# A change to a kernel

A Trainium2 kernel in raw Bass. Each change is traced through the code before it is run; then its result is given, and at the end why.

## The inputs

From the reference program:

~~~python
kernel_name = 'mk_xattn_ffn_d2_seqx_r4_5405a5'
~~~

The reference program's inputs, by name, type and shape:

~~~text
x: float32 [16, 100, 512]
ctx_512: float32 [16, 361, 128]
L0_xattn_Wq: float32 [2048, 512]
L0_xattn_w_kc_q: float32 [16, 128, 384]
L0_xattn_w_kc_kv: float32 [16, 128, 128]
L0_xattn_W_qr: float32 [16, 384, 64]
L0_xattn_W_kr: float32 [16, 128, 64]
L0_xattn_Wo: float32 [512, 2048]
L0_ffn_w_gate_up: float32 [4096, 512]
L0_ffn_w_proj: float32 [512, 2048]
L1_xattn_Wq: float32 [512, 512]
L1_xattn_Wkv_expand: float32 [1024, 128]
L1_xattn_Wout: float32 [512, 512]
L1_ffn_gate_weight: float32 [32, 512]
L1_ffn_gate_up_proj: float32 [32, 384, 512]
L1_ffn_down_proj: float32 [32, 512, 192]
L1_ffn_layer_alpha: float32 []
~~~

## The kernel

This version passes the check below. Parts that the changes do not touch are left out, as marked.

~~~python
from contextlib import ExitStack
import numpy as np
import concourse.bass as bass
from concourse import mybir
ALU = mybir.AluOpType
ACT = mybir.ActivationFunctionType
AX = mybir.AxisListType.X
F32 = mybir.dt.float32
F16 = mybir.dt.float16
BF16 = mybir.dt.bfloat16
P = 128
BATCH, SEQ, DIM = 16, 100, 512
TOK = BATCH * SEQ
KT = DIM // P
CB = 4
CH = CB * SEQ
NCH = BATCH // CB
# ... lines 18 to 23 left out
QG = 64
# ... lines 25 to 30 left out
class Steps:
    def __init__(self, core, name, per=1, depth=0):
        self.sem, self.per, self.depth = core.sem(name), per, depth
    def start(self, engine):
        engine.sem_inc(self.sem, self.per * self.depth)
    def after(self, n, part=None):
        return n * self.per + self.depth * self.per + (self.per if part is None else part)
    def room(self, n):
        return n * self.per + self.per
class Slots:
    def __init__(self, core, name, slots, per, depth=0):
# ... lines 42 to 47 left out
class Core:
# ... lines 49 to 54 left out
    def banks(self, ctx, name, n, dt=F32):
        return [ctx.enter_context(self.nc.psum_tensor(f"{name}{i}", [P, 512], dt)) for i in range(n)]
def constants(core, pool):
    nc, made = core.nc, core.made
# ... lines 59 to 85 left out
class LayerNorm:
    def __init__(self, core, ctx, tag, group, banks=2):
        self.core, self.group, self.nb = core, group, banks
# ... lines 89 to 95 left out
        self.ps = core.banks(ctx, f"{tag}_ps", banks)
# ... lines 97 to 100 left out
    def statistics(self, dve, g):
        nc, st = self.core.nc, self.st
        mean_sum, diff, m2, mean, d2, var, std, r0, q, rstd = (self.t[:, k, :] for k in range(10))
        steps = [0]
        def done(ins):
            steps[0] += 1
            ins.then_inc(self.small.sem, 1)
            dve.wait_ge(self.small.sem, self.small.after(g, steps[0]))
        for j in range(self.group):
            row = self.core.x_rows[:, bass.ds(g * self.group + j, 1), :].rearrange("p b f -> p (b f)")
            nc.vector.bn_stats(st[:, j, :], row).then_inc(self.stat.sem, 1)
        dve.wait_ge(self.stat.sem, self.stat.after(g))
        done(nc.vector.tensor_tensor(mean_sum, st[:, :, 1], st[:, :, 4], ALU.add))
        done(nc.vector.tensor_tensor(diff, st[:, :, 1], st[:, :, 4], ALU.subtract))
        done(nc.vector.tensor_tensor(m2, st[:, :, 2], st[:, :, 5], ALU.add))
        done(nc.vector.tensor_scalar(mean, mean_sum, 0.5, None, ALU.mult))
        done(nc.vector.tensor_tensor(d2, diff, diff, ALU.mult))
        done(nc.vector.scalar_tensor_tensor(var, d2, DIM / 4.0, m2, ALU.mult, ALU.add))
        done(nc.vector.tensor_scalar(var, var, 1.0 / DIM, LN_EPS, ALU.mult, ALU.add))
        dve.wait_ge(self.rooted.sem, self.rooted.after(g))
        done(nc.vector.reciprocal(r0, std))
        done(nc.vector.tensor_tensor(q, r0, r0, ALU.mult))
        done(nc.vector.tensor_tensor(q, q, var, ALU.mult))
        done(nc.vector.tensor_scalar(q, q, -0.5, 1.5, ALU.mult, ALU.add))
        done(nc.vector.tensor_tensor(rstd, r0, q, ALU.mult))
    def root(self, act, g):
        act.wait_ge(self.small.sem, self.small.after(g, 7))
        self.core.nc.scalar.activation(self.t[:, 6, :], self.t[:, 5, :], ACT.Sqrt).then_inc(self.rooted.sem, 1)
    def norm(self, dve, b, p, j):
        dve.wait_ge(self.turned.sem, self.turned.room(b))
        row = self.core.x_rows[:, bass.ds(b, 1), :].rearrange("p b f -> p (b f)")
        self.core.nc.vector.tensor_scalar(self.h[:, p, :], row, self.t[:, 3, bass.ds(j, 1)],
                                          self.t[:, 9, bass.ds(j, 1)], ALU.subtract, ALU.mult
                                          ).then_inc(self.normed.sem, 1)
    def turn(self, pe, b, p):
        pe.wait_ge(self.normed.sem, self.normed.after(b))
        pe.wait_ge(self.lo.sem, self.lo.room(b))
        for k in range(KT):
            last = self.core.nc.tensor.transpose(self.ps[p % self.nb][:, k * SEQ:(k + 1) * SEQ],
                                                 self.h[:, p, k * P:(k + 1) * P], self.core.ident[0:SEQ, 0:SEQ])
        last.then_inc(self.turned.sem, 1)
    def high(self, act, b, p):
        act.wait_ge(self.turned.sem, self.turned.after(b))
        self.core.nc.scalar.activation(self.cols(self.core.hT_hi, b), self.sums(p), ACT.Copy).then_inc(self.hi.sem, 1)
    def low(self, dve, b, p):
        dve.wait_ge(self.hi.sem, self.hi.after(b))
        self.core.nc.vector.tensor_tensor(self.cols(self.core.hT_lo, b), self.sums(p), self.cols(self.core.hT_hi, b),
                                          ALU.subtract).then_inc(self.lo.sem, 1)
    def start_pe(self, pe):
        self.turned.start(pe)
    def start_dve(self, dve):
        self.lo.start(dve)
def layer_norm(core, tag):
    with ExitStack() as ctx:
        ln = LayerNorm(core, ctx, tag, BATCH)
        with core.nc.Block() as block:
            @block.vector
            def _(dve):
                ln.start_dve(dve)
                ln.statistics(dve, 0)
                ln.norm(dve, 0, 0, 0)
                with dve.Fori(0, BATCH // 2 - 1) as i:
                    ln.norm(dve, i * 2 + 1, 1, i * 2 + 1)
                    ln.low(dve, i * 2, 0)
                    ln.norm(dve, i * 2 + 2, 0, i * 2 + 2)
                    ln.low(dve, i * 2 + 1, 1)
                ln.norm(dve, BATCH - 1, 1, BATCH - 1)
                ln.low(dve, BATCH - 2, 0)
                ln.low(dve, BATCH - 1, 1)
            @block.tensor
            def _(pe):
                ln.start_pe(pe)
                with pe.Fori(0, BATCH // 2) as i:
                    for p in range(2):
                        ln.turn(pe, i * 2 + p, p)
            @block.scalar
            def _(act):
                ln.root(act, 0)
                with act.Fori(0, BATCH // 2) as i:
                    for p in range(2):
                        ln.high(act, i * 2 + p, p)
def prepare(core, w):
# ... lines 183 to 192 left out
    w_in = Slots(core, "head_weights_in", 2, per=80)
# ... lines 194 to 196 left out
    with ExitStack() as ctx:
# ... lines 198 to 212 left out
        ln = LayerNorm(core, ctx, "ln0", BATCH)
# ... lines 214 to 224 left out
        with nc.Block() as block:
# ... lines 226 to 232 left out
                    sp.dma_start(kv[0:KEYT[2], p, 2, :], w["ctx"][b, 2 * P:KEYS, :]).then_inc(kv_in[p].sem, 16)
# ... lines 234 to 360 left out
            def _(dve):
# ... lines 362 to 385 left out
                nc.vector.scalar_tensor_tensor(core.kr_lo[:, :, :], kr[:, :, :], KR_SCALE, core.kr_hi[:, :, :],
                                               ALU.mult, ALU.subtract).then_inc(kr_lo, 1)
# ... lines 388 to 395 left out
def attention0(core):
# ... lines 397 to 413 left out
    with ExitStack() as ctx:
# ... lines 415 to 428 left out
        with nc.Block() as block:
# ... lines 430 to 439 left out
            def _(pe):
# ... lines 441 to 476 left out
                def turn(c, s, u):
                    if u == 0:
                        pe.wait_ge(weighed.sem, weighed.after(c * STEPS + s))
                    pe.wait_ge(p_free.sem, p_free.after(c * STEPS + s - 1, u + 1))
                    for hh in range(4):
                        last = nc.tensor.transpose(pb[u][0:KEYT[u], hh * SEQ:(hh + 1) * SEQ],
                                                   pr[:, s % 3, hh, u * P:u * P + KEYT[u]],
                                                   core.ident[0:SEQ, 0:SEQ])
                    last.then_inc(p_turned.sem, 1)
# ... lines 486 to 537 left out
            def _(act):
# ... lines 539 to 546 left out
                def probs_hi(c, s, u):
                    act.wait_ge(p_turned.sem, p_turned.after(c * STEPS + s, u + 1))
                    nc.scalar.activation(pT[0:KEYT[u], s % 2, 0, u, :], pb[u][0:KEYT[u], 0:CH],
                                         ACT.Copy).then_inc(p_hi.sem, 1)
# ... lines 551 to 556 left out
                with act.Fori(0, NCH) as c:
                    for hp in range(HP + 1):
# ... lines 559 to 562 left out
                        if hp >= 1:
                            act.wait_ge(qp_sum.sem, qp_sum.after(c * HP + hp - 1))
                            q = (hp - 1) % 2
                            nc.scalar.activation(qp[:, 0, 2 * hp - 2:2 * hp, :], sbank[:, 2 * q:2 * q + 2, 0:CH],
                                                 ACT.Copy, scale=1.0 / QP_DOWN).then_inc(qp_hi.sem, 1)
# ... lines 568 to 579 left out
                    for m in range(KT):
                        act.wait_ge(o_sum.sem, o_sum.after(c * KT + m))
                        nc.scalar.activation(oT[:, m % 2, :], ob[m % 2][:, 0:CH], ACT.Copy).then_inc(o_copied.sem, 1)
# ... lines 583 to 593 left out
            def _(dve):
# ... lines 595 to 604 left out
                def probs_lo(c, s, u):
                    dve.wait_ge(p_hi.sem, p_hi.after(c * STEPS + s, u + 1))
                    nc.vector.tensor_tensor(pT[0:KEYT[u], s % 2, 1, u, :], pb[u][0:KEYT[u], 0:CH],
                                            pT[0:KEYT[u], s % 2, 0, u, :], ALU.subtract).then_inc(p_free.sem, 1)
                def context_lo(c, s):
                    bi, g = divmod(s, GROUPS)
                    dve.wait_ge(ctx_hi.sem, ctx_hi.after(c * STEPS + s))
                    nc.vector.tensor_tensor(cT[:, 1, 4 * g:4 * g + 4, bi * SEQ:(bi + 1) * SEQ],
                                            ob[1][:, 0:CH].rearrange("p (h s) -> p h s", h=4),
                                            cT[:, 0, 4 * g:4 * g + 4, bi * SEQ:(bi + 1) * SEQ],
                                            ALU.subtract).then_inc(ctx_lo.sem, 1)
                with dve.Fori(0, NCH) as c:
                    for hp in range(HP + 1):
# ... lines 618 to 622 left out
                        if hp >= 1:
                            dve.wait_ge(qp_hi.sem, qp_hi.after(c * HP + hp - 1))
                            q = (hp - 1) % 2
                            nc.vector.scalar_tensor_tensor(qp[:, 1, 2 * hp - 2:2 * hp, :],
                                                           sbank[:, 2 * q:2 * q + 2, 0:CH], 1.0 / QP_DOWN,
                                                           qp[:, 0, 2 * hp - 2:2 * hp, :], ALU.mult, ALU.subtract
# ... lines 629 to 644 left out
                    for m in range(KT):
                        dve.wait_ge(o_turned.sem, o_turned.after(c * KT + m))
                        rows = x[:, bass.ds(c * CB, CB), m * P:(m + 1) * P]
                        nc.vector.scalar_tensor_tensor(rows, tb[m % 2][0:SEQ, :].rearrange("p (b f) -> p b f", b=CB),
                                                       1.0 / N_SCALE, rows, ALU.mult, ALU.add
# ... lines 650 to 658 stand in the diff
    stepped, final = Steps(core, "tern_step"), Steps(core, "tern_final", depth=D)
    with ExitStack() as ctx:
        w = core.sb(ctx, "tern_w", [P, D, DIM], F32)
        b = core.sb(ctx, "tern_b", [P, D, DIM], BF16)
        a = core.sb(ctx, "tern_a", [P, D, DIM], BF16)
        g = core.sb(ctx, "tern_g", [P, D, DIM], BF16)
        s = core.sb(ctx, "tern_s", [P, D, DIM], BF16)
# ... lines 666 to 746 stand in the diff
    gu = Steps(core, "gate_up_sum", depth=0)
    gated, act_hi = Steps(core, "gated"), Steps(core, "hidden_hi", depth=2)
    made, lo = Steps(core, "hidden_product", depth=2), Steps(core, "hidden_lo", depth=2)
    summed, squared = Steps(core, "square_sum"), Steps(core, "squared", depth=2)
# ... lines 751 to 757 stand in the diff
        sq = core.sb(ctx, "sq", [P, CH], F32)
        tot = core.sb(ctx, "sq_tot", [P, 2, CH], F32)
# ... lines 760 to 769 stand in the diff
        with nc.Block() as block:
            @block.tensor
            def _(pe):
                def up(c, t):
                    n = c * HT + t
                    pe.wait_ge(made.sem, made.room(n))
                    for ps, mt in ((g_ps[t % 2], t), (u_ps[t % 2], HT + t)):
                        for k in range(KT):
                            for a in (core.hT_hi, core.hT_lo):
                                last = nc.tensor.matmul(ps[:, 0:CH], weights(mt, k), a[:, k, bass.ds(c * CH, CH)],
# ... lines 780 to 782 left out
                def squares(c):
                    pe.wait_ge(summed.sem, summed.after(c * HT + HT - 1))
                    pe.wait_ge(added.sem, added.after(c * KT - 1))
                    for bi in range(CB):
                        last = nc.tensor.matmul(r_ps[0][0:SEQ, bi:bi + 1], tot[:, 1, bi * SEQ:(bi + 1) * SEQ],
                                                core.ones[:, :], start=True, stop=True)
                    last.then_inc(sq_turned.sem, 1)
                def down(c, m):
                    pe.wait_ge(lo.sem, lo.after(c * HT + HT - 1))
                    pe.wait_ge(d_copied.sem, d_copied.room(c * KT + m))
                    for k in range(HT):
                        for a in range(2):
                            last = nc.tensor.matmul(d_ps[m % 2][:, 0:CH],
                                                    core.wt[:, 2 * KT * HT // 4 + k, m * P:(m + 1) * P], hh[:, a, k, :],
                                                    start=(k == 0 and a == 0), stop=(k == HT - 1 and a == 1))
                    last.then_inc(d_sum.sem, 1)
                def rows(c, m):
                    pe.wait_ge(d_copied.sem, d_copied.after(c * KT + m))
                    pe.wait_ge(added.sem, added.room(c * KT + m))
# ... lines 802 to 813 stand in the diff
                        if m == 0:
# ... lines 815 to 820 stand in the diff
                act_hi.start(act)
                def gate(c, t):
                    n = c * HT + t
                    act.wait_ge(gu.sem, gu.after(n))
                    act.wait_ge(made.sem, made.room(n))
                    nc.scalar.activation(sg[:, t % 2, :], g_ps[t % 2][:, 0:CH], ACT.Silu).then_inc(gated.sem, 1)
# ... lines 827 to 844 stand in the diff
                with pool.Fori(0, NCH) as c:
                    for t in range(HT):
                        n = c * HT + t
                        pool.wait_ge(made.sem, made.after(n))
# ... lines 849 to 853 left out
                        if t:
                            nc.gpsimd.tensor_tensor(tot[:, 1, :], tot[:, 1, :], sq[:, :], ALU.add
                                                    ).then_inc(summed.sem, 1)
                        else:
                            pool.sem_inc(summed.sem, 1)
                        pool.wait_ge(summed.sem, summed.after(n))
            @block.vector
            def _(dve):
                made.start(dve)
                lo.start(dve)
                added.start(dve)
                sq_free.start(dve)
                def product(c, t):
                    n = c * HT + t
                    dve.wait_ge(gated.sem, gated.after(n))
                    dve.wait_ge(act_hi.sem, act_hi.room(n))
                    dve.wait_ge(squared.sem, squared.room(n))
                    dve.wait_ge(lo.sem, lo.room(n))
                    nc.vector.scalar_tensor_tensor(hf[:, t % 2, :], sg[:, t % 2, :], H_SCALE, u_ps[t % 2][:, 0:CH],
                                                   ALU.mult, ALU.mult).then_inc(made.sem, 1)
                def low(c, t):
                    dve.wait_ge(act_hi.sem, act_hi.after(c * HT + t))
                    nc.vector.tensor_tensor(hh[:, 1, t, :], hf[:, t % 2, :], hh[:, 0, t, :], ALU.subtract
                                            ).then_inc(lo.sem, 1)
                def inverse(c):
# ... lines 879 to 883 left out
                    v, root, y, z = (r[:, j, :] for j in range(4))
                    dve.wait_ge(sq_turned.sem, sq_turned.after(c))
                    done(nc.vector.tensor_scalar(v, r_ps[0][0:SEQ, 0:CB], 1.0 / (HID * H_SCALE ** 2), RMS_EPS,
                                                 ALU.mult, ALU.add))
                    dve.sem_inc(sq_free.sem, 1)
                    dve.wait_ge(rooted.sem, rooted.after(c))
                    done(nc.vector.reciprocal(y, root))
                    done(nc.vector.tensor_tensor(z, y, y, ALU.mult))
# ... lines 892 to 911 stand in the diff
    nc = core.nc
    x = core.x_rows
    w_in, w_hi, w_lo = core.sem("w1_in"), core.sem("w1_hi"), core.sem("w1_lo")
    lat_in = core.sem("lat_in")
    j_sum, j_hi = Steps(core, "proj_sum"), Steps(core, "proj_hi")
    scored, peak = Steps(core, "scored1"), Steps(core, "peak1")
    shifted, powered = Steps(core, "shifted1", depth=1), Steps(core, "exp1")
    totalled, inverse, weighed = Steps(core, "total1"), Steps(core, "inverse1"), Steps(core, "weighed1")
    turned, p_hi = Steps(core, "turned1", per=4), Steps(core, "p1_hi", per=4)
    pv, a_hi, a_lo = Steps(core, "pv1", depth=CB + 1), Steps(core, "a1_hi"), Steps(core, "a1_lo", depth=1)
    o_sum, o_copied, o_turned = Steps(core, "o1_sum"), Steps(core, "o1_copied", depth=2), Steps(core, "o1_turned")
    t_free = Steps(core, "turn1_taken", depth=2)
# ... lines 924 to 931 left out
    def use_turn(bi, m, more):
# ... lines 933 to 941 left out
    with ExitStack() as ctx:
# ... lines 943 to 966 left out
        with nc.Block() as block:
            @block.sync
            def _(sp):
                sp.dma_start(w_f[:, 0:KT, :], t["W1qT"].rearrange("(k p) n -> p k n", p=P)).then_inc(w_in, 16)
                sp.dma_start(w_f[:, 2 * KT:2 * KT + 2, :], t["W1kvT"].rearrange("p (k n) -> p k n", k=2)
                             ).then_inc(w_in, 16)
                sp.dma_start(w_f[:, KT:2 * KT, :], t["W1oT"].rearrange("(k p) n -> p k n", p=P)).then_inc(w_in, 16)
                sp.dma_start(lat[:, :, :], core.lat_parts).then_inc(lat_in, 16)
            @block.tensor
            def _(pe):
# ... lines 977 to 1012 left out
                def turn(c, bi, m, more):
                    n = use_turn(bi, m, more)
                    if m == 0:
                        pe.wait_ge(weighed.sem, weighed.after(c * CB + bi))
                    pe.wait_ge(t_free.sem, t_free.room(use(c, n)))
                    for j in range(HQ):
                        last = nc.tensor.transpose(tb[n % 2][0:SEQ, j * SEQ:(j + 1) * SEQ],
                                                   pr[:, bi % 3, HQ * m + j, :], core.ident[0:SEQ, 0:SEQ])
                    last.then_inc(turned.sem, 1)
                def values(c, bi, more):
                    pe.wait_ge(t_free.sem, t_free.after(use(c, use_turn(bi, KT - 1, more))))
# ... lines 1024 to 1041 left out
                def output_rows(c, m, more):
                    pe.wait_ge(o_copied.sem, o_copied.after(c * KT + m))
                    pe.wait_ge(t_free.sem, t_free.room(use(c, use_rows(m, more))))
# ... lines 1045 to 1048 left out
                def chunk(c, more):
                    for bi in range(CB + 2):
                        if bi >= 2:
                            for m in range(KT if bi >= CB else 2):
                                turn(c, bi - 2, m, more)
                                if bi >= CB and more:
                                    project_qk(c + 1, (bi - CB) * KT + m, use(c, use_qk((bi - CB) * KT + m)))
                        if bi < CB:
                            mask(c, bi)
                            for m in range(2, KT if bi >= 2 else 2):
                                turn(c, bi - 2, m, more)
                            scores(c, bi)
                        if bi < 2:
                            project_v(c, 2 * bi)
                            project_v(c, 2 * bi + 1)
                        if bi >= 2:
                            values(c, bi - 2, more)
                    for m in range(KT + 1):
                        if m < KT:
                            output(c, m)
                        if m >= 1:
                            output_rows(c, m - 1, more)
# ... lines 1071 to 1082 left out
            def _(act):
                o_copied.start(act)
                act.wait_ge(w_in, 48)
                for n, (out, a, b, scale) in enumerate(((wq, 0, KT, W1_Q), (wkv, 2 * KT, 2 * KT + 2, W1_KV),
                                                        (wo, KT, 2 * KT, W1_O))):
                    nc.scalar.activation(out[:, 0], w_f[:, a:b, :], ACT.Copy, scale=scale).then_inc(w_hi, 1)
                def project_hi(place, job):
                    act.wait_ge(j_sum.sem, j_sum.after(job))
                    o, ps, scale = place
                    nc.scalar.activation(o(0), ps, ACT.Copy, scale=scale).then_inc(j_hi.sem, 1)
# ... lines 1093 to 1096 left out
                def probs_hi(c, bi, m, more):
                    act.wait_ge(turned.sem, turned.after(c * CB + bi, m + 1))
                    nc.scalar.activation(pT[:, 0, HQ * m:HQ * (m + 1), :],
                                         tb[use_turn(bi, m, more) % 2][0:SEQ, 0:CH].rearrange("p (h k) -> p h k", h=HQ),
                                         ACT.Copy).then_inc(p_hi.sem, 1)
# ... lines 1102 to 1106 left out
                def chunk(c, more):
                    for bi in range(CB + 2):
                        for m in range(KT):
                            if bi >= 2:
                                probs_hi(c, bi - 2, m, more)
                            if m == 0 and 1 <= bi < CB + 1:
                                exps(c, bi - 1)
                            if bi >= CB and more:
                                j = (bi - CB) * KT + m
                                project_hi(qk_place(j, 1), job_qk(c, j))
                        if bi < 2:
                            for k in (2 * bi, 2 * bi + 1):
                                project_hi(v_place(k, use_v(k) % 2), job_v(c, k))
                        if bi >= 2:
                            attended_hi(c, bi - 2)
                    for m in range(KT):
                        act.wait_ge(o_sum.sem, o_sum.after(c * KT + m))
                        nc.scalar.activation(oT[:, m % 2, :], ob[m % 2][:, 0:CH], ACT.Copy).then_inc(o_copied.sem, 1)
# ... lines 1125 to 1138 left out
            def _(dve):
# ... lines 1140 to 1147 left out
                def project_lo(place, job):
                    dve.wait_ge(j_hi.sem, j_hi.after(job))
                    o, ps, scale = place
# ... lines 1151 to 1162 left out
                def totals(c, bi):
                    b = c * CB + bi
                    dve.wait_ge(powered.sem, powered.after(b))
                    nc.vector.tensor_reduce(sm[:, bi % 3, 1, :], pr[:, bi % 3], AX, ALU.add).then_inc(totalled.sem, 1)
                    dve.wait_ge(totalled.sem, totalled.after(b))
                    nc.vector.reciprocal(sm[:, bi % 3, 2, :], sm[:, bi % 3, 1, :]).then_inc(inverse.sem, 1)
                def probs_lo(c, bi, m, more):
                    dve.wait_ge(p_hi.sem, p_hi.after(c * CB + bi, m + 1))
                    nc.vector.tensor_tensor(pT[:, 1, HQ * m:HQ * (m + 1), :],
                                            tb[use_turn(bi, m, more) % 2][0:SEQ, 0:CH].rearrange("p (h k) -> p h k", h=HQ),
                                            pT[:, 0, HQ * m:HQ * (m + 1), :], ALU.subtract).then_inc(t_free.sem, 1)
                def attended_lo(c, bi):
                    dve.wait_ge(a_hi.sem, a_hi.after(c * CB + bi))
                    nc.vector.tensor_tensor(aT[:, 1, :, bi * SEQ:(bi + 1) * SEQ],
                                            pb[:, 0:CH].rearrange("p (m s) -> p m s", m=KT),
                                            aT[:, 0, :, bi * SEQ:(bi + 1) * SEQ], ALU.subtract).then_inc(a_lo.sem, 1)
                def chunk(c, more):
                    for bi in range(CB + 2):
                        for m in range(KT):
                            if bi >= 2:
                                probs_lo(c, bi - 2, m, more)
                            if m == 0 and bi == CB:
                                totals(c, bi - 1)
                            if bi >= CB and more:
                                j = (bi - CB) * KT + m
                                project_lo(qk_place(j, 1), job_qk(c, j))
                        if 1 <= bi < CB:
                            totals(c, bi - 1)
                        if bi < CB:
                            peak_and_shift(c, bi)
                        if bi < 2:
                            for k in (2 * bi, 2 * bi + 1):
                                project_lo(v_place(k, use_v(k) % 2), job_v(c, k))
                        if bi >= 2:
                            attended_lo(c, bi - 2)
                    for m in range(KT):
                        dve.wait_ge(o_turned.sem, o_turned.after(c * KT + m))
                        rows = x[:, bass.ds(c * CB, CB), m * P:(m + 1) * P]
                        nc.vector.scalar_tensor_tensor(rows, tb[m % 2][0:SEQ, :].rearrange("p (b f) -> p b f", b=CB),
                                                       1.0 / (K_UP * W1_O), rows, ALU.mult, ALU.add
                                                       ).then_inc(t_free.sem, 1)
# ... lines 1204 to 1211 left out
def route(core, t):
# ... lines 1213 to 1216 left out
    with ExitStack() as ctx:
# ... lines 1218 to 1225 left out
        mx, den, total, best, empty, pick, first, norm = (per_tok[:, k, :] for k in range(8))
        cT = core.sb(ctx, "combine_T", [NEXP, TOK], F32)
        ps = core.banks(ctx, "logit_ps", 1)[0]
# ... lines 1229 to 1320 left out
def experts(core, t):
    nc = core.nc
    SL, BODY = PAIRS * NCH, 2 * NCH
    w_in, c_in = Steps(core, "expert_in", per=32), Slots(core, "combine_in", 2, per=64)
# ... lines 1325 to 1327 left out
    made, h_hi, h_lo = Steps(core, "h2", depth=2), Steps(core, "h2_hi", depth=2), Steps(core, "h2_lo", depth=2)
    down, added = Steps(core, "down2", per=KT, depth=1), Steps(core, "added2", per=2, depth=1)
    cleared = core.sem("acc_cleared")
    with ExitStack() as ctx:
# ... lines 1332 to 1354 left out
        with nc.Block() as block:
            @block.sync
            def _(sp):
                def loads(q, p, i):
# ... lines 1359 to 1362 left out
                    sp.dma_start(stage_gu[:, :, :], t["gu"][q]).then_inc(w_in.sem, 16)
                    sp.dma_start(stage_d[:, :, :], t["down"][q]).then_inc(w_in.sem, 16)
                    if not isinstance(q, int):
                        sp.wait_ge(weighed.sem, weighed.after(q * NCH - 1 - NCH))
                    for part, rows in ((0, slice(0, P)), (1, slice(0, P)), (2, slice(0, P // 2))):
                        src = core.combine[bass.ds(q * 2 + part % 2, 1), :]
                        sp.dma_start(cb[rows, p, part, :], src.to_broadcast([rows.stop, TOK])).then_inc(c_in[p].sem, 16)
# ... lines 1370 to 1377 left out
            def _(pe):
                down.start(pe)
                def up(i, l, u):
                    ch, wp, n = l % NCH, l // NCH % 2, slot(i, l) * 3 + u
                    pe.wait_ge(made.sem, made.room(n))
# ... lines 1383 to 1393 left out
                def downs(i, l):
                    wp, L = l // NCH % 2, slot(i, l)
                    pe.wait_ge(h_lo.sem, h_lo.after(L * 3 + 2))
                    for m in range(KT):
                        if m % 2 == 0:
                            pe.wait_ge(added.sem, added.after(L - 1, m // 2 + 1))
# ... lines 1400 to 1413 left out
            def _(act):
                h_hi.start(act)
                def unit(i, l, u):
                    n, b = slot(i, l) * 3 + u, (l * 3 + u) % 2
                    act.wait_ge(gu.sem, gu.after(slot(i, l), u + 1))
                    act.wait_ge(made.sem, made.room(n))
                    nc.scalar.activation(sg[:, b, :], g_ps[b][:, 0:CH], ACT.Silu, scale=1.0 / W2).then_inc(gated.sem, 1)
                def high(i, l, u):
                    n, b = slot(i, l) * 3 + u, (l * 3 + u) % 2
                    act.wait_ge(made.sem, made.after(n))
                    nc.scalar.activation(hh[:, l % 2, 0, u, :], hf[:, b, :], ACT.Copy).then_inc(h_hi.sem, 1)
                def split_hi(q, wp, k):
                    nc.scalar.activation(wg[:, wp, 0, k, :], stage_gu[:, k, :], ACT.Copy, scale=W2).then_inc(w_hi.sem, 1)
                    f = slice(k * P, (k + 1) * P)
                    nc.scalar.activation(wd[:, wp, 0, :, f], stage_d[:, :, f], ACT.Copy, scale=W2).then_inc(w_hi.sem, 1)
# ... lines 1429 to 1434 left out
                def body(i, l, more):
# ... lines 1436 to 1444 left out
                    for k in PIECES[l % NCH]:
                        q = pair(i, l) + 1
                        act.wait_ge(w_in.sem, w_in.after(q))
                        act.wait_ge(down.sem, down.after(slot(i, l // NCH * NCH) - 1))
                        split_hi(q, (l // NCH + 1) % 2, k)
                def first():
                    act.wait_ge(w_in.sem, w_in.after(0))
# ... lines 1452 to 1472 left out
            def _(dve):
# ... lines 1474 to 1476 left out
                def split_lo(q, wp, k, n):
                    f = slice(k * P, (k + 1) * P)
                    dve.wait_ge(w_hi.sem, w_hi.after(q, 2 * k + 1))
                    nc.vector.scalar_tensor_tensor(wg[:, wp, 1, k, :], stage_gu[:, k, :], W2, wg[:, wp, 0, k, :],
                                                   ALU.mult, ALU.subtract).then_inc(w_lo.sem, 1)
                    dve.wait_ge(w_hi.sem, w_hi.after(q, 2 * k + 2))
                    nc.vector.scalar_tensor_tensor(wd[:, wp, 1, :, f], stage_d[:, :, f], W2, wd[:, wp, 0, :, f],
                                                   ALU.mult, ALU.subtract).then_inc(w_lo.sem, 1)
                def product(i, l, u):
# ... lines 1486 to 1489 left out
                    nc.vector.scalar_tensor_tensor(hf[:, b, :], sg[:, b, :], 1.0 / W2, u_ps[b][:, 0:CH],
                                                   ALU.mult, ALU.mult).then_inc(made.sem, 1)
                def low(i, l, u):
                    n, b = slot(i, l) * 3 + u, (l * 3 + u) % 2
                    dve.wait_ge(h_hi.sem, h_hi.after(n))
                    nc.vector.tensor_tensor(hh[:, l % 2, 1, u, :], hf[:, b, :], hh[:, l % 2, 0, u, :], ALU.subtract
                                            ).then_inc(h_lo.sem, 1)
                def add(i, l):
                    ch = l % NCH
                    for m in range(0, KT, 2):
                        dve.wait_ge(down.sem, down.after(slot(i, l), m + 2))
                        acc = core.accT[:, m:m + 2, ch * CH:(ch + 1) * CH]
                        nc.vector.tensor_tensor(acc, d_ps[:, m:m + 2, 0:CH], acc, ALU.add).then_inc(added.sem, 1)
# ... lines 1503 to 1523 left out
def finish(core, out):
    nc = core.nc
    copied, turned = Steps(core, "end_copied"), Steps(core, "end_turned", depth=2)
    added = Steps(core, "end_added", depth=2)
    stored = Slots(core, "stored", 2, per=16)
    x = core.x_rows
    with ExitStack() as ctx:
        cols = core.sb(ctx, "end_cols", [P, 2, KT, SEQ], F32)
        ps = core.banks(ctx, "end_ps", 2)
        with nc.Block() as block:
# ... lines 1534 to 1542 left out
            def _(pe):
                turned.start(pe)
                with pe.Fori(0, BATCH // 2) as i:
                    for p in range(2):
                        b = i * 2 + p
                        pe.wait_ge(copied.sem, copied.after(b))
                        pe.wait_ge(added.sem, added.room(b))
# ... lines 1550 to 1554 left out
            def _(dve):
                added.start(dve)
                with dve.Fori(0, BATCH // 2) as i:
                    for p in range(2):
                        b = i * 2 + p
                        dve.wait_ge(turned.sem, turned.after(b))
                        rows = x[:, b, :]
                        nc.vector.scalar_tensor_tensor(rows, ps[p][0:SEQ, :], 1.0 / W2, rows, ALU.mult, ALU.add
                                                       ).then_inc(added.sem, 1)
            @block.sync
            def _(sp):
                with sp.Fori(0, BATCH // 2) as i:
                    for p in range(2):
                        b = i * 2 + p
                        sp.wait_ge(added.sem, added.after(b))
# ... lines 1570 to 1580 left out
def build(nc, t, out):
    with ExitStack() as whole:
        core = Core(nc, whole)
        core.kv_parts = nc.dram_tensor("kv_parts", [BATCH, P, 4 * 3 * DC], F16, kind="Internal").ap()
        core.lat_parts = nc.dram_tensor("lat_parts", [P, 2, TOK], F16, kind="Internal").ap()
        core.combine = nc.dram_tensor("combine", [NEXP, TOK], F32, kind="Internal").ap()
        core.x_rows = core.sb(whole, "x_rows", [SEQ, BATCH, DIM], F32)
        core.hT_hi = core.sb(whole, "hT_hi", [P, KT, TOK], F16)
        core.hT_lo = core.sb(whole, "hT_lo", [P, KT, TOK], F16)
        core.ident = core.sb(whole, "ident", [P, P], F32)
        core.ident_b = core.sb(whole, "ident_b", [P, P], BF16)
        core.gsum = core.sb(whole, "gsum", [P, P], BF16)
        core.unseen = core.sb(whole, "unseen", [SEQ, 4, SEQ], BF16)
        core.causal = core.sb(whole, "causal", [SEQ, 4, SEQ], BF16)
        core.ones = core.sb(whole, "ones", [P, 1], F32)
        core.made = core.sem("const_made")
        core.descend = core.sb(whole, "descend", [SEQ, NEXP], F32)
        with ExitStack() as layer:
            core.C_hi = core.sb(layer, "C_hi", [P, KT, HEADS * RD], F16)
            core.C_lo = core.sb(layer, "C_lo", [P, KT, HEADS * RD], F16)
            core.N_hi = core.sb(layer, "N_hi", [P, HEADS, DIM], F16)
            core.N_lo = core.sb(layer, "N_lo", [P, HEADS, DIM], F16)
            core.kr_hi = core.sb(layer, "kr_hi", [P, HEADS // 2, DC], F16)
# ... lines 1604 to 1615 stand in the diff
        route(core, t)
        experts(core, t)
        finish(core, out)
def laid_out(i):
    f = {k: np.asarray(v) for k, v in i.items()}
# ... lines 1621 to 1629 left out
    t["tern"] = np.concatenate([gu, f["L0_ffn_w_proj"].T.reshape(HT, P, DIM)])
# ... lines 1631 to 1651 left out
~~~

## The check

Each version is built for the chip and then run in the instruction-level simulator with its race detector on. The run must end, and the outputs must be finite and agree with the reference within bounds. A version can fail by a data race, a semaphore race, a deadlock, NaN or inf, wrong values, a read of memory that it has not written, or a refusal by the build. The simulator fills memory that was never written with NaN and refuses most reads of bytes that still belong to an earlier tile. The race detector takes semaphore waits and drains, with what follows from them, as order. Queue order serves between TensorE's matmuls and transposes, except in the row-tile case below; on another engine it does not order a compute instruction's write after an earlier compute instruction's read, whatever the distance. It also counts as data races, when nothing orders them, two engines on one PSUM bank and 32-partition quadrant, reads included; two matmuls from different row tiles of one tiling mode into one bank and quadrant; and two Pool instructions in which different Q7 cores both read or both write the same 16 partitions, the cores being counted from each operand's start partition. A wait on an engine's compute instruction covers its earlier compute instructions. Most reads of SBUF or PSUM bytes last written under another tensor's name are refused, padding included.

## Change 1, to the kernel above

~~~diff
--- before.py
+++ after.py
@@ -650,9 +650,9 @@
                                                        ).then_inc(t_free.sem, 1)
 UNITS = KT * 2 * HID // DIM + HT
 Q_SPLIT = 257.0 / 512.0
-def ternary_weights(core, w_dram):
+def ternary_and_norm(core, w_dram):
     nc = core.nc
-    D = 3
+    D = UNITS // BATCH
     w_in = Slots(core, "tern_in", D, per=16)
     rounded, spread = Steps(core, "tern_rounded", per=3, depth=D), Steps(core, "tern_spread")
     scaled, masked, made = Steps(core, "tern_scale"), Steps(core, "tern_mask"), Steps(core, "tern_magnitude", per=2)
@@ -666,81 +666,97 @@
         m = core.sb(ctx, "tern_m", [P, D, DIM], BF16)
         q = core.sb(ctx, "tern_q", [P, D, DIM], BF16)
         ps = core.banks(ctx, "tern_ps", D)
+        ln = LayerNorm(core, ctx, "ln1", BATCH)
         with nc.Block() as block:
             @block.sync
             def _(sp):
-                with sp.Fori(0, UNITS // D) as i:
-                    for p in range(D):
-                        sp.wait_ge(rounded.sem, rounded.room(i * D + p))
-                        sp.dma_start(w[:, p, :], w_dram[i * D + p]).then_inc(w_in[p].sem, 16)
+                with sp.Fori(0, BATCH) as j:
+                    for k in range(D):
+                        sp.wait_ge(rounded.sem, rounded.room(j * D + k))
+                        sp.dma_start(w[:, k, :], w_dram[j * D + k]).then_inc(w_in[k].sem, 16)
             @block.scalar
             def _(act):
                 rounded.start(act)
-                with act.Fori(0, UNITS // D) as i:
-                    for p in range(D):
-                        n = i * D + p
-                        act.wait_ge(w_in[p].sem, w_in[p].after(i))
-                        act.wait_ge(final.sem, final.room(n))
-                        nc.scalar.activation(b[:, p, :], w[:, p, :], ACT.Copy).then_inc(rounded.sem, 1)
-                        nc.scalar.activation(a[:, p, :], w[:, p, :], ACT.Abs).then_inc(rounded.sem, 1)
-                        nc.scalar.activation(g[:, p, :], w[:, p, :], ACT.Sign).then_inc(rounded.sem, 1)
+                def round_off(j, k):
+                    n = j * D + k
+                    act.wait_ge(w_in[k].sem, w_in[k].after(j))
+                    act.wait_ge(final.sem, final.room(n))
+                    nc.scalar.activation(b[:, k, :], w[:, k, :], ACT.Copy).then_inc(rounded.sem, 1)
+                    nc.scalar.activation(a[:, k, :], w[:, k, :], ACT.Abs).then_inc(rounded.sem, 1)
+                    nc.scalar.activation(g[:, k, :], w[:, k, :], ACT.Sign).then_inc(rounded.sem, 1)
+                ln.root(act, 0)
+                with act.Fori(0, BATCH // 2) as i:
+                    for p in range(2):
+                        for k in range(D):
+                            round_off(i * 2 + p, k)
+                        ln.high(act, i * 2 + p, p)
             @block.tensor
             def _(pe):
-                with pe.Fori(0, UNITS // D) as i:
-                    for p in range(D):
-                        n = i * D + p
-                        pe.wait_ge(rounded.sem, rounded.after(n, 2))
-                        nc.tensor.matmul(ps[p][:, :], core.gsum[:, :], a[:, p, :], start=True, stop=True
-                                         ).then_inc(spread.sem, 1)
+                ln.start_pe(pe)
+                with pe.Fori(0, BATCH // 2) as i:
+                    for p in range(2):
+                        j = i * 2 + p
+                        for k in range(D):
+                            pe.wait_ge(rounded.sem, rounded.after(j * D + k, 2))
+                            nc.tensor.matmul(ps[k][:, :], core.gsum[:, :], a[:, k, :], start=True, stop=True
+                                             ).then_inc(spread.sem, 1)
+                        ln.turn(pe, j, p)
             @block.vector
             def _(dve):
-                def scale_and_mask(i, p):
-                    n = i * D + p
+                def scale_and_mask(j, k):
+                    n = j * D + k
                     dve.wait_ge(spread.sem, spread.after(n))
-                    nc.vector.tensor_scalar(s[:, p, :], ps[p][:, :], 1.0 / QG, QS_MIN, ALU.mult, ALU.max
+                    nc.vector.tensor_scalar(s[:, k, :], ps[k][:, :], 1.0 / QG, QS_MIN, ALU.mult, ALU.max
                                             ).then_inc(scaled.sem, 1)
                     dve.wait_ge(scaled.sem, scaled.after(n))
-                    nc.vector.scalar_tensor_tensor(m[:, p, :], s[:, p, :], Q_SPLIT, a[:, p, :], ALU.mult, ALU.is_lt
+                    nc.vector.scalar_tensor_tensor(m[:, k, :], s[:, k, :], Q_SPLIT, a[:, k, :], ALU.mult, ALU.is_lt
                                                    ).then_inc(masked.sem, 1)
-                def magnitude(i, p):
-                    n = i * D + p
+                def magnitude(j, k):
+                    n = j * D + k
                     dve.wait_ge(stepped.sem, stepped.after(n))
-                    nc.vector.tensor_tensor(m[:, p, :], q[:, p, :], a[:, p, :], ALU.subtract).then_inc(made.sem, 1)
+                    nc.vector.tensor_tensor(m[:, k, :], q[:, k, :], a[:, k, :], ALU.subtract).then_inc(made.sem, 1)
                     dve.wait_ge(made.sem, made.after(n, 1))
-                    nc.vector.tensor_tensor(s[:, p, :], a[:, p, :], m[:, p, :], ALU.add).then_inc(made.sem, 1)
+                    nc.vector.tensor_tensor(s[:, k, :], a[:, k, :], m[:, k, :], ALU.add).then_inc(made.sem, 1)
+                def turn(j, p, more):
+                    ln.norm(dve, j, p, j)
+                    for k in range(D):
+                        if k < D - 1 or more:
+                            scale_and_mask(j + (k + 1) // D, (k + 1) % D)
+                        magnitude(j, k)
+                    ln.low(dve, j, p)
+                ln.start_dve(dve)
+                ln.statistics(dve, 0)
                 scale_and_mask(0, 0)
-                with dve.Fori(0, UNITS // D - 1) as i:
-                    for p in range(D):
-                        scale_and_mask(i + (p + 1) // D, (p + 1) % D)
-                        magnitude(i, p)
-                for p in range(D):
-                    if p < D - 1:
-                        scale_and_mask(UNITS // D - 1, p + 1)
-                    magnitude(UNITS // D - 1, p)
+                with dve.Fori(0, BATCH // 2 - 1) as i:
+                    for p in range(2):
+                        turn(i * 2 + p, p, True)
+                turn(BATCH - 2, 0, True)
+                turn(BATCH - 1, 1, False)
             @block.gpsimd
             def _(pool):
                 final.start(pool)
-                def ternary(i, p):
-                    n = i * D + p
+                def ternary(j, k):
+                    n = j * D + k
                     pool.wait_ge(masked.sem, masked.after(n))
-                    nc.gpsimd.tensor_tensor(q[:, p, :], m[:, p, :], s[:, p, :], ALU.mult).then_inc(stepped.sem, 1)
-                def signed(i, p):
-                    n = i * D + p
+                    nc.gpsimd.tensor_tensor(q[:, k, :], m[:, k, :], s[:, k, :], ALU.mult).then_inc(stepped.sem, 1)
+                def signed(j, k):
+                    n = j * D + k
                     pool.wait_ge(made.sem, made.after(n))
                     pool.wait_ge(rounded.sem, rounded.after(n))
-                    nc.gpsimd.tensor_tensor(core.wt[:, n, :], s[:, p, :], g[:, p, :], ALU.mult
+                    nc.gpsimd.tensor_tensor(core.wt[:, n, :], s[:, k, :], g[:, k, :], ALU.mult
                                             ).then_inc(final.sem, 1)
                 ternary(0, 0)
-                with pool.Fori(0, UNITS // D - 1) as i:
-                    for p in range(D):
-                        ternary(i + (p + 1) // D, (p + 1) % D)
-                        signed(i, p)
-                for p in range(D):
-                    if p < D - 1:
-                        ternary(UNITS // D - 1, p + 1)
-                    signed(UNITS // D - 1, p)
+                with pool.Fori(0, BATCH - 1) as j:
+                    for k in range(D):
+                        ternary(j + (k + 1) // D, (k + 1) % D)
+                        signed(j, k)
+                for k in range(D):
+                    if k < D - 1:
+                        ternary(BATCH - 1, k + 1)
+                    signed(BATCH - 1, k)
 QS_MIN = 1e-8
 H_SCALE = 16.0
+NORM_AT = (2, 5, 8, 11)
 def ffn0(core):
     nc = core.nc
     x = core.x_rows
@@ -751,7 +767,7 @@
     sq_turned, inv = Steps(core, "square_rows"), Steps(core, "inverse_rms", per=6)
     rooted, sq_free = Steps(core, "rms_rooted"), Steps(core, "squares_free", depth=1)
     d_sum, d_copied = Steps(core, "down_sum"), Steps(core, "down_copied", depth=2)
-    d_turned, added = Steps(core, "down_turned"), Steps(core, "down_added", per=CB, depth=2)
+    d_turned, added = Steps(core, "down_turned"), Steps(core, "down_added", per=CB, depth=1)
     with ExitStack() as ctx:
         sg = core.sb(ctx, "sg", [P, 2, CH], F32)
         hf = core.sb(ctx, "hf", [P, 2, CH], F32)
@@ -760,10 +776,11 @@
         hh = core.sb(ctx, "hid", [P, 2, HT, CH], F16)
         dT = core.sb(ctx, "dT", [P, 2, CH], F32)
         r = core.sb(ctx, "rms", [SEQ, 4, CB], F32)
+        ln = LayerNorm(core, ctx, "ln2", CB, banks=1)
         g_ps = core.banks(ctx, "gate_ps", 2)
         u_ps = core.banks(ctx, "up_ps", 2)
         d_ps = core.banks(ctx, "down_ps", 2)
-        r_ps = core.banks(ctx, "row_ps", 2)
+        r_ps = core.banks(ctx, "row_ps", 1)
         def weights(mt, k):
             n = k * (2 * HT // 4) + mt // 4
             return core.wt[:, n, (mt % 4) * P:(mt % 4 + 1) * P]
@@ -802,12 +819,15 @@
                     if m == 0:
                         pe.wait_ge(inv.sem, inv.after(c, 1))
                     for bi in range(CB):
-                        last = nc.tensor.transpose(r_ps[m % 2][0:SEQ, bi * P:(bi + 1) * P],
+                        last = nc.tensor.transpose(r_ps[0][0:SEQ, bi * P:(bi + 1) * P],
                                                    dT[:, m % 2, bi * SEQ:(bi + 1) * SEQ], core.ident[:, :])
                     last.then_inc(d_turned.sem, 1)
-                with pe.Fori(0, NCH) as c:
+                def chunk(c, before):
                     for t in range(HT):
                         up(c, t)
+                        if before and t in NORM_AT:
+                            b = NORM_AT.index(t)
+                            ln.turn(pe, (c - 1) * CB + b, b % 2)
                     for m in range(KT + 1):
                         if m < KT:
                             down(c, m)
@@ -815,6 +835,12 @@
                             squares(c)
                         if m >= 1:
                             rows(c, m - 1)
+                ln.start_pe(pe)
+                chunk(0, False)
+                with pe.Fori(1, NCH) as c:
+                    chunk(c, True)
+                for b in range(CB):
+                    ln.turn(pe, (NCH - 1) * CB + b, b % 2)
             @block.scalar
             def _(act):
                 d_copied.start(act)
@@ -827,18 +853,29 @@
                 def high(c, t):
                     act.wait_ge(made.sem, made.after(c * HT + t))
                     nc.scalar.activation(hh[:, 0, t, :], hf[:, t % 2, :], ACT.Copy).then_inc(act_hi.sem, 1)
-                with act.Fori(0, NCH) as c:
+                def chunk(c, before):
+                    if before:
+                        ln.root(act, c - 1)
                     for t in range(HT + 1):
                         if t < HT:
                             gate(c, t)
                         if t >= 1:
                             high(c, t - 1)
+                        if before and t in NORM_AT:
+                            b = NORM_AT.index(t)
+                            ln.high(act, (c - 1) * CB + b, b % 2)
                     for m in range(KT):
                         act.wait_ge(d_sum.sem, d_sum.after(c * KT + m))
                         nc.scalar.activation(dT[:, m % 2, :], d_ps[m % 2][:, 0:CH], ACT.Copy).then_inc(d_copied.sem, 1)
                         if m == 0:
                             act.wait_ge(inv.sem, inv.after(c, 1))
                             nc.scalar.activation(r[:, 1, :], r[:, 0, :], ACT.Sqrt).then_inc(rooted.sem, 1)
+                chunk(0, False)
+                with act.Fori(1, NCH) as c:
+                    chunk(c, True)
+                ln.root(act, NCH - 1)
+                for b in range(CB):
+                    ln.high(act, (NCH - 1) * CB + b, b % 2)
             @block.gpsimd
             def _(pool):
                 squared.start(pool)
@@ -892,20 +929,36 @@
                     done(nc.vector.tensor_tensor(z, z, v, ALU.mult))
                     done(nc.vector.tensor_scalar(z, z, -0.5 / H_SCALE, 1.5 / H_SCALE, ALU.mult, ALU.add))
                     done(nc.vector.tensor_tensor(y, y, z, ALU.mult))
-                with dve.Fori(0, NCH) as c:
+                def chunk(c, before):
+                    if before:
+                        dve.wait_ge(added.sem, added.after(c * KT - 1))
+                        ln.statistics(dve, c - 1)
                     for t in range(HT + 1):
+                        if before and t in NORM_AT:
+                            b = NORM_AT.index(t)
+                            ln.norm(dve, (c - 1) * CB + b, b % 2, b)
                         if t < HT:
                             product(c, t)
                         if t >= 1:
                             low(c, t - 1)
+                        if before and t in NORM_AT:
+                            ln.low(dve, (c - 1) * CB + b, b % 2)
                     inverse(c)
                     for m in range(KT):
                         dve.wait_ge(d_turned.sem, d_turned.after(c * KT + m))
                         for bi in range(CB):
                             rows = x[:, bass.ds(c * CB + bi, 1), m * P:(m + 1) * P].rearrange("p b f -> p (b f)")
-                            nc.vector.scalar_tensor_tensor(rows, r_ps[m % 2][0:SEQ, bi * P:(bi + 1) * P],
+                            nc.vector.scalar_tensor_tensor(rows, r_ps[0][0:SEQ, bi * P:(bi + 1) * P],
                                                            r[:, 2, bi:bi + 1], rows, ALU.mult, ALU.add
                                                            ).then_inc(added.sem, 1)
+                chunk(0, False)
+                with dve.Fori(1, NCH) as c:
+                    chunk(c, True)
+                dve.wait_ge(added.sem, added.after(NCH * KT - 1))
+                ln.statistics(dve, NCH - 1)
+                for b in range(CB):
+                    ln.norm(dve, (NCH - 1) * CB + b, b % 2, b)
+                    ln.low(dve, (NCH - 1) * CB + b, b % 2)
 W1_Q, W1_KV, W1_O = 16.0, 64.0, 64.0
 K_UP = 16.0
 def attention1(core, t):
@@ -1604,12 +1657,10 @@
             core.kr_lo = core.sb(layer, "kr_lo", [P, HEADS // 2, DC], F16)
             prepare(core, t)
             attention0(core)
-        layer_norm(core, "ln1")
         with ExitStack() as layer:
             core.wt = core.sb(layer, "wt", [P, UNITS, DIM], BF16)
-            ternary_weights(core, t["tern"])
+            ternary_and_norm(core, t["tern"])
             ffn0(core)
-        layer_norm(core, "ln2")
         attention1(core, t)
         layer_norm(core, "ln3")
         core.accT = core.sb(whole, "accT", [P, KT, TOK], F32)
~~~

### Trace

1. Hunks in order.
 - `ternary_weights` becomes `ternary_and_norm`; `D = 3` becomes `UNITS // BATCH`. This touches the slot counts of `w`, `b`, `a`, `g`, `s`, `m`, `q`, the `tern_ps` banks and the depths of `rounded` and `final`.
 - A `LayerNorm` "ln1" (16 rows, two banks) enters that block. SP, ACT, PE, DVE and Pool loops run over j = 0..15 with k inside.
 - `NORM_AT = (2, 5, 8, 11)` is new.
 - `added` goes from depth 2 to 1, and `row_ps` from two banks to one. "ln2" enters `ffn0` with `CB` and `banks=1`.
 - PE, ACT and DVE in `ffn0` get `chunk(c, before)`, peeled at c = 0, with a tail for the last chunk's norm.
 - Both separate `layer_norm` calls go.

2. Does `D` still cover all units? `UNITS = KT * 2 * HID // DIM + HT`, which is 3·HT when HT = HID/128. With HT = 16 it is 48, D = 3, and j·3+k runs 0..47. With HT = 12 it would be 36, D would be 2, and units 32..35 would never be written although `down` reads them. The lines that set HID are left out. The old `UNITS // D` loops fit either value. A loop rewritten over BATCH only makes sense for 48, but this stays a residual doubt.

3. PSUM count. Ternary block: 3 `tern_ps` and 2 `ln1` banks, 5. `ffn0`: 2 gate, 2 up, 2 down, 1 row, 1 `ln2`, 8. The Trainium skill's PSUM page gives 8 banks of 2 KiB per partition, so this is full but fits.

4. SBUF growth is one `h` of two 512-wide fp32 rows (4 KiB) and small statistics per block. The persistent tensors are about 60 KiB, `wt` 48 KiB, and `ffn0`'s own tiles about 40 KiB. That is far from the limit.

5. Does the ternary block deadlock? DVE at j does `norm(j)`, then scale(3j+1), magnitude(3j), scale(3j+2), magnitude(3j+1), scale(3j+3), magnitude(3j+2), `low(j)`. Scale(3j+3) needs `spread` of the next j, which PE issues after `turn(j)`. `turn(j)` needs `normed.after(j)`, already issued, and an older `lo`. ACT reaches `round_off(j+1, 0)` after `ln.high(j)`, which needs only `turned(j)`. That `round_off` waits `final.room(3j+3)`, so signed(3j), which needs made(3j) and, in Pool's order, ternary(3j+1). DVE has issued both producers by then. No cycle. At j = 15, `more` is False and scale(48) is skipped; Pool skips ternary(48) too. Counts agree.

6. The first trip: ACT executes `rounded.start`, then `ln.root(act, 0)`, which waits for step 7 of `small`. DVE's `statistics` runs before `scale_and_mask(0, 0)` and needs only `rooted`. Neither waits on the weights. This closes.

7. `tern_ps[k]` reuse: matmul n waits `rounded.after(n, 2)`, and the ACT work for n waits `final.room(n)`, hence signed(n−3), made(n−3), and DVE's earlier read of the bank. Ordered.

8. `row_ps` with one bank. `added` has per = 4, depth 1: start gives 4, `room(n)` = 4n+4, met when n groups of four adds are done. `rows(c, m)` thus waits for every earlier group, so DVE has left the bank. `squares(c)` waits `added.after(c * KT - 1)`: for c = 0 that is −4+4+4 = 4, met by the start; for c = 1, 12+4+4 = 20 = 4+16. `rows(c, 0)` waits `inv.after(c, 1)`, after `v` has read the squares. PE issues `squares` at m = 0 and `rows(c, 0)` at m = 1. Closed.

9. Could one row bank stall? PE goes down(0), squares, down(1), rows(0), down(2), rows(1). rows(1) waits for add(0), which DVE runs on `d_turned` 0. ACT copies depend on `d_sum` and, after m = 0, on `inv`. No cycle.

10. `ln2` inside chunk c. At t = 2: DVE has issued products 0, 1 and low(0), then `norm(b0)`, product(2), low(1), `ln.low(b0)`. PE does up(2) then `turn(b0)`; up(2) needs only product(0). ACT does gate(2), high(1), `ln.high(b0)`. product(2) needs gate(2), low(1) needs high(1), and `ln.low` needs `ln.high`, which needs the turn. All producers stand earlier on their queues. t = 5, 8, 11 repeat this. PE needs HT > 11, which 12 and 16 both satisfy.

11. One `ln2` bank: the depth of `lo` is left out. Can turn(b+1) overwrite it before low(b) has read it? In the tail, turn(b+1) waits `normed.after(b+1)`, and DVE issues norm(b+1) after low(b); a wait covers that engine's earlier instructions. In the chunk the same normed wait serves. low(b) itself waits `hi(b)`, so ACT's read is covered. Closed without the depth.

12. `hT_hi` columns of chunk c−1 are rewritten during chunk c. Their readers are PE's `up(c-1, ...)`, issued before `turn`. ACT's high waits `turned.after(b)`, covering those matmuls, and DVE's `ln.low` waits on `hi`. `up(c)` reads other columns. Ordered.

13. `x_rows`: DVE waits `added.after(c * KT - 1)` before `statistics(dve, c - 1)`; the tail waits `added.after(15)` = 60+4+4 = 68 = 4+64. Every add of the chunk is covered. Later adds touch other rows.

14. Statistics tile `t` is now reused across groups. Queue order on DVE does not order a write after an earlier read. The last norm of group c−2 reads `t[:, 3]` and `t[:, 9]`; DVE's own `ln.low` waits `hi`, which follows `turned`, which follows `normed`. That orders it. `std` is written by ACT after `small.after(g, 7)`, past the previous `reciprocal`. `var` is rewritten after the earlier `rooted` wait.

15. Semaphore values for g > 0: `done` runs 12 times per group and `bn_stats` 4 times. The `per` of `small` and `stat` sits in left-out lines; earlier callers printed here used only g = 0, so those values were never exercised at g > 0. The constructor takes `group`, which suggests `stat` is sized by it.

16. Slot parity: b = (c−1)·4 + 0..3 with p = b % 2 keeps alternating across chunks, so `h[:, p]` is guarded by `turned.room(b)` with the same spacing as in `layer_norm`. Operands are the same kinds as in `layer_norm`; no GpSimd instruction gains PSUM.

17. Weighing. No printed line gives a fault. The riskiest access is the single `row_ps` bank shared by `squares`, `rows` and the adds, closed by `pe.wait_ge(added.sem, added.room(c * KT + m))` with depth 1. The doubts left are `UNITS` and the hidden `per` values. The forecast is a pass.

Verdict before the run: it passes the check (chance of passing: 80 in 100).

### Result

The version deadlocked.

~~~text
DeadlockException: Deadlock detected!
simulate(): machine quiescent with 15 timeline(s) still parked — deadlock:
  Core 0: ACT waits for PE, PE waits for DVE, DVE waits for ACT.
  The program has branches, so an instruction said to be still to come may never run.
  Core 0: ACT is stuck at I-12769 (FusedRegOps, just before kernel.py:144): ln2_turned (Sem190) is 2 and must be >= 3. PE I-4740 (Matmult, kernel.py:139) would add 1, but comes 3 instructions after I-4737, where PE is stuck; 7 more instructions would add to it.
  Core 0: PE is stuck at I-4737 (Matmult, kernel.py:139): ln2_lo (Sem192) is 0 and must be >= 1. DVE I-5976 (TensorTensor, kernel.py:147) would add 1, but comes 1 instruction after I-12783, where DVE is stuck; 7 more instructions would add to it.
  Core 0: DVE is stuck at I-127
~~~

## Trying a fix

PE stands in `ln.turn` at the wait for `ln2_lo`, which is 0 and must reach 1: `room(0)` is 0·1 + 1. ACT needs `ln2_turned` 3 and sees 2, the credit of `ln.start_pe(pe)`, so `ln.high` waits for that turn. DVE's own line is cut, but PE's line places it one instruction before the `TensorTensor` of `ln.low`, likely at the wait for `hi`. The first low needs the first high, which needs the turn.

The added vector code of `ffn0` calls `ln.statistics`, `ln.norm` and `ln.low` but never `ln.start_dve(dve)`, though `layer_norm` and `ternary_and_norm` do. A repair can supply the bank's initial credit, once, before `chunk(0, False)`, so it joins the other starts. No other printed norm lacks a start.

~~~diff
--- before.py
+++ after.py
@@ -901,4 +901,5 @@
                 added.start(dve)
                 sq_free.start(dve)
+                ln.start_dve(dve)
                 def product(c, t):
                     n = c * HT + t
~~~

The credit lets the first turn pass, then high and low follow. Later turns wait for `normed`, which DVE raises after the previous low, so one bank stays safe. PE had passed the wait for `normed`, so group 0 of the statistics completes. The left-out depth of `lo` must be at least 1, and the hidden `per` of `small` has yet to serve groups 1 to 3. Those doubts are small; a pass is likely. Chance of passing: 90 in 100.

The patched version passed the check.

The run confirms that the added start closes the cycle, and with it that the left-out depth of `lo` is at least 1; the patched version was not run on a chip. The patch cures the fault: it adds one increment and no wait. "before `chunk(0, False)`" is stricter than needed: with `before` False that call holds no norm, so any place ahead of `dve.Fori(1, NCH)` would do. The starts of `ln0` in `prepare` are left out.

## Why change 1 failed

The deciding rule is from the code: a `room` wait needs its `start`. `room(n)` is `n * self.per + self.per`, which leaves out the depth, so the first turn asks for a full `per` that only `self.lo.start(dve)` can give before the first `low`. Before the change `layer_norm` protected "ln2": `ln.start_dve(dve)` stands first in its vector block. The `lo.start(dve)` in `ffn0` raises "hidden_lo", another semaphore. A chip run (not run) would hang too; the Trainium skill's page on debugging hangs names unsatisfiable semaphore waits as a cause.

The trace in hindsight. Step 10 went wrong: "All producers stand earlier on their queues." It listed what the products and the two `low` steps need but never what `turn(b0)` itself waits for, and so left out `pe.wait_ge(self.lo.sem, self.lo.room(b))`. Step 11 looked at the same semaphore, noted that its depth is left out, and ended "Closed without the depth". It tested whether the bank could be overwritten too early, never whether the first wait could be met. Step 1 did not list the starts either.

The printed code was enough: the vector block of `ffn0` has four starts, none of them `ln.start_dve(dve)`, while `ternary_and_norm` has it.

Step 17 is false for the same reason where it says "No printed line gives a fault." The doubts kept in step 17, `UNITS` and the hidden `per` values, were not the fault, and the patched version passed with both unchanged.

To carry over. When a helper with per-engine start methods is inlined into another block, match every `room` wait with a `start` that some engine runs without itself depending on that wait, and compute the first wait's value against the semaphore's starting value. A local name such as `lo` does not stand in for the helper's `self.lo`.
